# A change to a kernel

A Trainium2 kernel in raw Bass. Each change is traced through the code before it is run; then its result is given, and at the end why.

## The inputs

From the reference program:

~~~python
kernel_name = 'mk_adaln_ffn_d1_seqx_r2_8be9c0'
_drawn_inputs = setup_inputs
def setup_inputs(seed: int=0):
    np.random.seed(seed)
    _w = jnp.asarray
    def _rec_inputs():
        import jax
        import jax.numpy as jnp
        _rk = jax.random.key(seed)
        x = -7.109e-05 + 0.9999 * jax.random.normal(jax.random.fold_in(_rk, 1), (64, 128, 2048), jnp.float32)
        _lenS = 128 - jax.random.randint(jax.random.fold_in(_rk, 7), (64,), 0, max(1, 128 // 4) + 1, jnp.int32)
        _lenS2 = 128 - jax.random.randint(jax.random.fold_in(_rk, 8), (64,), 0, max(1, 128 // 4) + 1, jnp.int32)
        itok_B_0_15 = jax.random.randint(jax.random.fold_in(_rk, 11), (64,), 0, 16, jnp.int32)
        return (x, itok_B_0_15)
    x, itok_B_0_15 = _rec_inputs()
    def _L0_cond_setup():
        import jax, jax.numpy as jnp
        import numpy as np
        B, C, T = (64, 128, 2048)
        S, D = (16, 128)
        key = jax.random.key(seed)
        k1, k2, k3 = jax.random.split(key, 3)
        x = jax.random.normal(k1, (B, C, T), dtype=jnp.float32)
        condition = jax.random.randint(k2, (B,), 0, S, dtype=jnp.int64)
        bound = float(np.sqrt(6.0 / C))
        weights = jax.random.uniform(k3, (S, C, D), dtype=jnp.float32, minval=-bound, maxval=bound)
        return {'x': x, 'condition': condition, 'weights': weights}
    _L0_cond_all = _L0_cond_setup()
    _L0_cond_in = {k: v for k, v in _L0_cond_all.items() if k in ('weights',)}
    del _L0_cond_all
    def _L0_ffn_setup():
        import jax, jax.numpy as jnp
        import numpy as np
        K_TOP = 8
        key = jax.random.key(seed)
        k1, k2, k3 = jax.random.split(key, 3)
        B, S, H, E = (4, 2048, 2048, 64)
        hidden_states = jax.random.normal(k1, (B, S, H), dtype=jnp.float32)
        router_weight = jax.random.normal(k2, (E, H), dtype=jnp.float32)
        router_bias = jnp.zeros((E,), dtype=jnp.float32)
        expert_bias = jax.random.normal(k3, (E, H), dtype=jnp.float32) * 0.1
        return {'hidden_states': hidden_states, 'router_weight': router_weight, 'router_bias': router_bias, 'expert_bias': expert_bias}
    _L0_ffn_all = _L0_ffn_setup()
    _L0_ffn_in = {k: v for k, v in _L0_ffn_all.items() if k in ('router_weight', 'router_bias', 'expert_bias')}
    del _L0_ffn_all
    return {'x': x, 'itok_B_0_15': itok_B_0_15, 'L0_cond_weights': _L0_cond_in['weights'], 'L0_ffn_router_weight': _L0_ffn_in['router_weight'], 'L0_ffn_router_bias': _L0_ffn_in['router_bias'], 'L0_ffn_expert_bias': _L0_ffn_in['expert_bias']}
def setup_inputs(seed=0):
    import zlib
    import numpy as np
    out = dict(_drawn_inputs(seed))
    spreads = {'L0_ffn_router_bias': (0.0, 0.1)}
    factors = {}
    for name, (base, spread) in spreads.items():
        noise = np.random.default_rng([zlib.crc32(name.encode()), seed]).standard_normal(out[name].shape)
        drawn = base * np.exp(spread * noise) if base else spread * noise
        out[name] = jnp.asarray(drawn.astype(out[name].dtype))
    for name, factor in factors.items():
        out[name] = (out[name] * factor).astype(out[name].dtype)
    return out
~~~

## The kernel

This version passes the check below.

~~~python
from contextlib import ExitStack
import concourse.bass as bass
from concourse import mybir
F32 = mybir.dt.float32
F32R = mybir.dt.float32r
I32 = mybir.dt.int32
ALU = mybir.AluOpType
ACT = mybir.ActivationFunctionType
AX = mybir.AxisListType
P = 128
PIECE = 512
LOWEST = -3.0e38
XRING = 8
UNROLL = 4
def adaln_router(nc, x, condition, weights, router_weight, router_bias, expert_bias, out):
    B, C, T = x.shape
    S, _, D = weights.shape
    E = router_weight.shape[0]
    PIECES = T // PIECE
    SLOTS = 2 * PIECES
    BLOCKS = PIECE // P
    TB = T // P
    HALF = T // 2
    PH = PIECES // 2
    LOOPS = B // 2 // UNROLL - 1
    assert C == P and D == P and E == 64 and B % (2 * UNROLL) == 0 and PIECES == 4
    with ExitStack() as ctx:
        def sb(name, shape, dt=F32):
            return ctx.enter_context(nc.sbuf_tensor(name, shape, dt))
        def bank(name):
            return ctx.enter_context(nc.psum_tensor(name, [P, PIECE], F32))
        def sem(name):
            return ctx.enter_context(nc.semaphore(name))
        ident = sb("ident", [P, P])
        cond_sb = sb("cond_sb", [1, B], I32)
        bias_sb = sb("bias_sb", [P, E])
        router_hl = sb("router_hl", [P, TB, 2, E], F32R)
        expert_hl = sb("expert_hl", [P, T], F32R)
        w_all_hl = sb("w_all_hl", [P, 2, S, D], F32R)
        x_sb = sb("x_sb", [P, XRING, T])
        x_hi = sb("x_hi", [P, 2, T], F32R)
        x_lo = sb("x_lo", [P, 2, T], F32R)
        out_sb = sb("out_sb", [P, 2, T])
        w_sb = sb("w_sb", [P, 4, D])
        w_hl = sb("w_hl", [P, 8, 2, D], F32R)
        xt_hi = sb("xt_hi", [P, 2, BLOCKS, 2, P], F32R)
        xt_lo = sb("xt_lo", [P, 2, BLOCKS, 2, P], F32R)
        kept_t_hi = sb("kept_t_hi", [P, 2, 2, P], F32R)
        kept_t_lo = sb("kept_t_lo", [P, 2, 2, P], F32R)
        w_sum = sb("w_sum", [P, 2, 2])
        zt_sb = sb("zt_sb", [P, 2, P])
        z_sb = sb("z_sb", [P, 2, E])
        logits = sb("logits", [P, 2, E])
        rest = sb("rest", [P, 2, E])
        top8 = sb("top8", [P, 2, 8])
        neg_max = sb("neg_max", [P, 2])
        e_all = sb("e_all", [P, 2, E])
        e_rest = sb("e_rest", [P, 2, E])
        e_kept = sb("e_kept", [P, 2, E])
        sums = sb("sums", [P, 2, 2])
        inv_sums = sb("inv_sums", [P, 2, 2])
        kept_twice = sb("kept_twice", [P, 2, 2, E])
        w_all = out_sb[:, 0, :].rearrange("p (s d) -> p s d", s=S)
        expert_sb = out_sb[:, 1, :]
        router_sb = x_sb[0:E, XRING - 1, :]
        xt_ps = [bank(f"xt_ps{i}") for i in range(4)]
        p_ps = [bank(f"p_ps{i}") for i in range(2)]
        zt_ps = bank("zt_ps")
        scores_ps = bank("scores_ps")
        z_ps = scores_ps[:, 0:4 * E]
        logits_ps = scores_ps[:, 4 * E:6 * E]
        kept_t_ps = scores_ps[:, 0:2 * P]
        x_loaded = [sem(f"x_loaded{i}") for i in range(XRING)]
        first_half_loaded = [sem(f"first_half_loaded{i}") for i in range(2)]
        out_stored = [sem(f"out_stored{i}") for i in range(2)]
        router_loaded = sem("router_loaded")
        w_loaded = sem("w_loaded")
        expert_loaded = sem("expert_loaded")
        bias_loaded = sem("bias_loaded")
        cond_loaded = sem("cond_loaded")
        ident_zero = sem("ident_zero")
        ident_ready = sem("ident_ready")
        router_in_ps = sem("router_in_ps")
        router_hi_ready = sem("router_hi_ready")
        router_ready = sem("router_ready")
        expert_hi_ready = sem("expert_hi_ready")
        expert_ready = sem("expert_ready")
        w_all_hi_ready = sem("w_all_hi_ready")
        w_all_ready = sem("w_all_ready")
        x_lo_ready = sem("x_lo_ready")
        xt_in_ps = sem("xt_in_ps")
        xt_hi_ready = sem("xt_hi_ready")
        xt_lo_ready = sem("xt_lo_ready")
        p_ready = sem("p_ready")
        finished = sem("finished")
        routed = sem("routed")
        x_hi_ready = sem("x_hi_ready")
        w_hl_ready = sem("w_hl_ready")
        w_ready = sem("w_ready")
        zt_ready = sem("zt_ready")
        z_in_ps = sem("z_in_ps")
        z_ready = sem("z_ready")
        logits_in_ps = sem("logits_in_ps")
        logits_ready = sem("logits_ready")
        top8_ready = sem("top8_ready")
        rest_ready = sem("rest_ready")
        neg_max_ready = sem("neg_max_ready")
        exp_ready = sem("exp_ready")
        e_kept_ready = sem("e_kept_ready")
        inv_ready = sem("inv_ready")
        kept_ready = sem("kept_ready")
        w_sum_ready = sem("w_sum_ready")
        kept_t_in_ps = sem("kept_t_in_ps")
        kept_t_hi_ready = sem("kept_t_hi_ready")
        kept_t_ready = sem("kept_t_ready")
        def is_loop(m):
            return not isinstance(m, int)
        def wait(eng, s, value):
            if is_loop(value) or value > 0:
                eng.wait_ge(s, value)
        def steps(eng, step):
            for j in range(-UNROLL, 0):
                i = UNROLL + j
                step(0, j, True, i >= 1, i >= 2)
            with eng.Fori(0, LOOPS) as m:
                for j in range(UNROLL):
                    step(m, j, True, True, True)
            step(LOOPS, 0, False, True, True)
            step(LOOPS, 1, False, False, True)
        def first(m, o):
            return not is_loop(m) and 4 * m + o == 0
        def loads(m, o, r):
            return 16 * (m + (2 * o + r) // XRING + 1)
        block = ctx.enter_context(nc.Block())
        @block.sync
        def _(sp):
            def load(m, o, r):
                b = 8 * m + 2 * o + r
                wait(sp, finished, PIECES * (b - XRING + 1))
                place = (2 * o + r) % XRING
                sp.dma_start(x_sb[:, place, :], x[b, :, :]).then_inc(x_loaded[place], 16)
            def store(m, o, r):
                b = 8 * m + 2 * o + r
                for h in range(2):
                    sp.wait_ge(finished, PIECES * b + PH * (h + 1))
                    sp.dma_start(out[b, :, h * HALF:(h + 1) * HALF],
                                 out_sb[:, r, h * HALF:(h + 1) * HALF]).then_inc(out_stored[r], 16)
            sp.dma_start(router_sb, router_weight).then_inc(router_loaded, 16)
            for h, landed in ((0, first_half_loaded), (1, x_loaded)):
                for r in range(2):
                    cols = slice(h * HALF, (h + 1) * HALF)
                    sp.dma_start(x_sb[:, r, cols], x[r, :, cols]).then_inc(landed[r], 16)
            sp.dma_start(cond_sb[:, :], condition).then_inc(cond_loaded, 16)
            sp.dma_start(w_all, weights.rearrange("s c d -> c s d")).then_inc(w_loaded, 16)
            load(0, 1, 0)
            load(0, 1, 1)
            sp.dma_start(bias_sb[:, :], router_bias.to_broadcast([P, E])).then_inc(bias_loaded, 16)
            for r in range(2):
                sp.dma_start(expert_sb[r * E:(r + 1) * E, :], expert_bias).then_inc(expert_loaded, 16)
            load(0, 2, 0)
            load(0, 2, 1)
            sp.wait_ge(router_in_ps, 1)
            for r in range(2):
                load(0, 3, r)
                store(0, 0, r)
            with sp.Fori(0, LOOPS) as m:
                for i in range(UNROLL, 2 * UNROLL):
                    for r in range(2):
                        load(m, i, r)
                        store(m, i - 3, r)
            for o in range(1, UNROLL):
                for r in range(2):
                    store(LOOPS, o, r)
            for s in out_stored:
                sp.wait_ge(s, 16 * B)
        @block.tensor
        def _(pe):
            def transposes(m, o, v):
                r, n = v % 2, v // 2
                if first(m, o) and n == 0:
                    pe.wait_ge(first_half_loaded[r], 16)
                if n == (PH if first(m, o) else 0):
                    pe.wait_ge(x_loaded[(2 * o + r) % XRING], loads(m, o, r))
                wait(pe, xt_lo_ready, SLOTS * (4 * m + o) + v - 3)
                for q in range(BLOCKS):
                    c0 = n * PIECE + q * P
                    last = pe.transpose(xt_ps[v % 4][:, q * P:(q + 1) * P],
                                        x_sb[:, (2 * o + r) % XRING, c0:c0 + P], ident[:, :])
                last.then_inc(xt_in_ps, 1)
            def route(m, o, n):
                i = 4 * m + o
                if n == 0:
                    wait(pe, zt_ready, i)
                pe.wait_ge(xt_lo_ready, SLOTS * i + 2 * n + 2)
                for q in range(BLOCKS):
                    t = n * BLOCKS + q
                    for xt in (xt_hi, xt_lo):
                        last = pe.matmul(zt_ps[:, 0:2 * P],
                                         router_hl[:, t, :, :].rearrange("p a e -> p (a e)"),
                                         xt[:, n % 2, q, :, :].rearrange("p r c -> p (r c)"),
                                         start=(t == 0 and xt is xt_hi),
                                         stop=(t == TB - 1 and xt is xt_lo))
                last.then_inc(routed, 1)
            def turn_z(m, o):
                i = 4 * m + o
                wait(pe, kept_t_ready, i)
                wait(pe, logits_ready, i)
                pe.wait_ge(zt_ready, i + 1)
                for r in range(2):
                    last = pe.transpose(z_ps[:, r * 2 * E:(r + 1) * 2 * E], zt_sb[:, r, :], ident[:, :])
                last.then_inc(z_in_ps, 1)
            def score(m, o):
                i = 4 * m + o
                pe.wait_ge(w_ready, 2 * i + 2)
                pe.wait_ge(z_ready, i + 1)
                for r in range(2):
                    last = pe.matmul(logits_ps[:, r * E:(r + 1) * E], w_sb[:, (2 * o + r) % 4, :],
                                     z_sb[:, r, :], start=True, stop=True)
                last.then_inc(logits_in_ps, 1)
            def turn_kept(m, o):
                i = 4 * m + o
                pe.wait_ge(kept_ready, 2 * i + 2)
                for r in range(2):
                    last = pe.transpose(kept_t_ps[:, r * P:(r + 1) * P],
                                        kept_twice[:, r, :, :].rearrange("p a e -> p (a e)"), ident[:, :])
                last.then_inc(kept_t_in_ps, 1)
            def project(m, o, v):
                r, n = v // PIECES, v % PIECES
                b = 8 * m + 2 * o + r
                pe.wait_ge(x_lo_ready, PIECES * b + n + 1)
                wait(pe, finished, PIECES * b + n - 1)
                acc = p_ps[n % 2][:, :]
                cols = slice(n * PIECE, (n + 1) * PIECE)
                w = w_hl[:, (2 * o + r) % 8, :, :]
                if n == 0:
                    pe.wait_ge(w_hl_ready, b + 1)
                pe.matmul(acc, w[:, 0, :], x_hi[:, r, cols], start=True, stop=False)
                pe.matmul(acc, w[:, 0, :], x_lo[:, r, cols], start=False, stop=False)
                pe.matmul(acc, w[:, 1, :], x_hi[:, r, cols], start=False, stop=False)
                if v == 0:
                    pe.wait_ge(kept_t_ready, 4 * m + o + 1)
                pe.matmul(acc, kept_t_hi[:, o % 2, r, :], expert_hl[:, cols], start=False, stop=False)
                pe.matmul(acc, kept_t_lo[:, o % 2, r, :], expert_hl[:, cols],
                          start=False, stop=True).then_inc(p_ready, 1)
            pe.wait_ge(ident_ready, 1)
            pe.wait_ge(router_loaded, 16)
            for t in range(TB):
                q = t % (TB // 2)
                last = pe.transpose(p_ps[t // (TB // 2)][:, q * E:(q + 1) * E],
                                    router_sb[:, t * P:(t + 1) * P], ident[0:E, 0:E])
            last.then_inc(router_in_ps, 1)
            def step(m, j, new, mid, old):
                i = UNROLL + j
                for v in range(SLOTS):
                    if new:
                        transposes(m, i, v)
                    if mid and v == 3:
                        score(m, i - 1)
                    if mid and v == 7:
                        turn_kept(m, i - 1)
                    if old:
                        if i == 2 and v == 0:
                            pe.wait_ge(expert_ready, 1)
                        project(m, i - 2, v)
                    if mid and v == 1:
                        turn_z(m, i - 1)
                    if mid and v == 0:
                        route(m, i - 1, PIECES - 1)
                    if new and v in ((2, 4, 6) if old else (3, 5, 7)):
                        if i == 0 and v == 3:
                            pe.wait_ge(router_ready, 2)
                        route(m, i, v // 2 - 1)
            steps(pe, step)
        @block.scalar
        def _(act):
            def xt_high(m, o, v):
                r, n = v % 2, v // 2
                i = 4 * m + o
                act.wait_ge(xt_in_ps, SLOTS * i + v + 1)
                wait(act, routed, PIECES * i + n - 1)
                act.copy(xt_hi[:, n % 2, :, r, :],
                         xt_ps[v % 4][:, :].rearrange("p (q c) -> p q c", c=P)).then_inc(xt_hi_ready, 1)
            def x_high(m, o, r, h):
                b = 8 * m + 2 * o + r
                act.wait_ge(x_loaded[(2 * o + r) % XRING], loads(m, o, r))
                wait(act, p_ready, PIECES * (b - 1))
                cols = slice(h * HALF, (h + 1) * HALF)
                act.copy(x_hi[:, r, cols], x_sb[:, (2 * o + r) % XRING, cols]).then_inc(x_hi_ready, 1)
            def zt_copy(m, o):
                i = 4 * m + o
                act.wait_ge(routed, PIECES * (i + 1))
                act.copy(zt_sb[:, :, :], zt_ps[:, 0:2 * P].rearrange("p (r c) -> p r c", r=2)).then_inc(zt_ready, 1)
            def exponentials(m, o):
                i = 4 * m + o
                wait(act, inv_ready, i)
                act.wait_ge(neg_max_ready, i + 1)
                for r in range(2):
                    act.activation(e_all[:, r, :], logits[:, r, :], ACT.Exp, bias=neg_max[:, r:r + 1],
                                   accum_out=sums[:, 1, r:r + 1]).then_inc(exp_ready, 1)
                act.wait_ge(rest_ready, 2 * i + 2)
                for r in range(2):
                    act.activation(e_rest[:, r, :], rest[:, r, :], ACT.Exp,
                                   bias=neg_max[:, r:r + 1]).then_inc(exp_ready, 1)
            def kept_high(m, o):
                i = 4 * m + o
                wait(act, p_ready, SLOTS * (i - 1))
                act.wait_ge(kept_t_in_ps, i + 1)
                act.copy(kept_t_hi[:, o % 2, :, :],
                         kept_t_ps.rearrange("p (r c) -> p r c", r=2)).then_inc(kept_t_hi_ready, 1)
            def norm(m, o):
                i = 4 * m + o
                wait(act, kept_t_in_ps, i)
                act.wait_ge(inv_ready, i + 1)
                for r in range(2):
                    act.mul(kept_twice[:, r, :, :], e_kept[:, r, :].unsqueeze(1).to_broadcast([P, 2, E]),
                            inv_sums[:, 0, r:r + 1]).then_inc(kept_ready, 1)
                wait(act, finished, SLOTS * (i - 1))
                for r in range(2):
                    act.mul(w_sum[:, o % 2, r:r + 1], sums[:, 0, r:r + 1],
                            inv_sums[:, 1, r:r + 1]).then_inc(w_sum_ready, 1)
            act.wait_ge(router_in_ps, 1)
            for g in range(2):
                act.copy(router_hl[:, g * TB // 2:(g + 1) * TB // 2, 0, :],
                         p_ps[g][:, :].rearrange("p (t e) -> p t e", e=E)).then_inc(router_hi_ready, 1)
            def step(m, j, new, mid, old):
                i = UNROLL + j
                for v in range(SLOTS):
                    if i == 0 and v == 7:
                        act.wait_ge(w_loaded, 16)
                        act.copy(w_all_hl[:, 0, :, :], w_all).then_inc(w_all_hi_ready, 1)
                    if i == 1 and v == 4:
                        act.wait_ge(expert_loaded, 32)
                        act.copy(expert_hl[:, :], expert_sb).then_inc(expert_hi_ready, 1)
                    if mid and v == 1:
                        zt_copy(m, i - 1)
                    if new:
                        xt_high(m, i, v)
                    if mid and v == 6:
                        norm(m, i - 1)
                    if mid and v == 7:
                        kept_high(m, i - 1)
                    if old and v in (0, 2):
                        x_high(m, i - 2, 1, v // 2)
                    if mid and v in (5, 6):
                        x_high(m, i - 1, 0, v - 5)
                    if mid and v == 4:
                        exponentials(m, i - 1)
            steps(act, step)
        @block.vector
        def _(dve):
            def xt_low(m, o, v):
                r, n = v % 2, v // 2
                dve.wait_ge(xt_hi_ready, SLOTS * (4 * m + o) + v + 1)
                dve.tensor_tensor(xt_lo[:, n % 2, :, r, :], xt_ps[v % 4][:, :].rearrange("p (q c) -> p q c", c=P),
                                  xt_hi[:, n % 2, :, r, :].bitcast(F32), ALU.subtract).then_inc(xt_lo_ready, 1)
            def z_sum(m, o):
                dve.wait_ge(z_in_ps, 4 * m + o + 1)
                dve.tensor_reduce(z_sb[:, :, :], z_ps.rearrange("p (r a e) -> p r e a", r=2, a=2),
                                  AX.X, ALU.add).then_inc(z_ready, 1)
            def add_bias(m, o):
                i = 4 * m + o
                dve.wait_ge(logits_in_ps, i + 1)
                wait(dve, exp_ready, 4 * i)
                dve.tensor_tensor(logits[:, :, :], logits_ps.rearrange("p (r e) -> p r e", r=2),
                                  bias_sb[:, :].unsqueeze(1).to_broadcast([P, 2, E]),
                                  ALU.add).then_inc(logits_ready, 1)
            def top(m, o):
                for r in range(2):
                    dve.max(top8[:, r, :], logits[:, r, :]).then_inc(top8_ready, 1)
                dve.wait_ge(top8_ready, 2 * (4 * m + o) + 2)
                dve.tensor_scalar(neg_max[:, :], top8[:, :, 0], -1.0, None,
                                  ALU.mult).then_inc(neg_max_ready, 1)
                for r in range(2):
                    dve.match_replace(rest[:, r, :], top8[:, r, :], logits[:, r, :],
                                      LOWEST).then_inc(rest_ready, 1)
            def keep(m, o):
                i = 4 * m + o
                dve.wait_ge(exp_ready, 4 * i + 4)
                for r in range(2):
                    dve.scalar_tensor_tensor(e_kept[:, r, :], e_all[:, r, :], 1.0, e_rest[:, r, :],
                                             ALU.mult, ALU.subtract,
                                             accum_out=sums[:, 0, r:r + 1]).then_inc(e_kept_ready, 1)
                dve.wait_ge(e_kept_ready, 2 * i + 2)
                dve.reciprocal(inv_sums[:, :, :], sums[:, :, :]).then_inc(inv_ready, 1)
            def kept_low(m, o):
                dve.wait_ge(kept_t_hi_ready, 4 * m + o + 1)
                dve.tensor_tensor(kept_t_lo[:, o % 2, :, :],
                                  kept_t_ps.rearrange("p (r c) -> p r c", r=2),
                                  kept_t_hi[:, o % 2, :, :].bitcast(F32), ALU.subtract).then_inc(kept_t_ready, 1)
            def finish(m, o, v):
                r, n = v // PIECES, v % PIECES
                cols = slice(n * PIECE, (n + 1) * PIECE)
                if v == 0:
                    dve.wait_ge(w_sum_ready, 2 * (4 * m + o) + 2)
                if n == 0:
                    wait(dve, out_stored[r], 32 * (4 * m + o))
                dve.wait_ge(p_ready, SLOTS * (4 * m + o) + v + 1)
                dve.scalar_tensor_tensor(out_sb[:, r, cols], p_ps[n % 2][:, :], w_sum[:, o % 2, r:r + 1],
                                         x_sb[:, (2 * o + r) % XRING, cols],
                                         ALU.mult, ALU.add).then_inc(finished, 1)
            for g in range(2):
                dve.wait_ge(router_hi_ready, g + 1)
                dve.tensor_tensor(router_hl[:, g * TB // 2:(g + 1) * TB // 2, 1, :],
                                  p_ps[g][:, :].rearrange("p (t e) -> p t e", e=E),
                                  router_hl[:, g * TB // 2:(g + 1) * TB // 2, 0, :].bitcast(F32),
                                  ALU.subtract).then_inc(router_ready, 1)
            def step(m, j, new, mid, old):
                i = UNROLL + j
                for v in range(SLOTS):
                    if i == 1 and v == 0:
                        dve.wait_ge(w_all_hi_ready, 1)
                        dve.tensor_tensor(w_all_hl[:, 1, :, :], w_all, w_all_hl[:, 0, :, :].bitcast(F32),
                                          ALU.subtract).then_inc(w_all_ready, 1)
                    if i == 1 and v == 5:
                        dve.wait_ge(expert_hi_ready, 1)
                        dve.tensor_tensor(expert_hl[E:2 * E, :], expert_sb[E:2 * E, :],
                                          expert_hl[E:2 * E, :].bitcast(F32),
                                          ALU.subtract).then_inc(expert_ready, 1)
                    if new:
                        xt_low(m, i, v)
                    if mid and v == 7:
                        kept_low(m, i - 1)
                    if mid and v == 2:
                        z_sum(m, i - 1)
                    if mid and v == 3:
                        if i == 1:
                            dve.wait_ge(bias_loaded, 16)
                        add_bias(m, i - 1)
                        dve.wait_ge(logits_ready, 4 * m + i)
                    if mid and v == 5:
                        keep(m, i - 1)
                    if old:
                        if i == 2 and v == 0:
                            dve.wait_ge(w_all_ready, 1)
                            dve.wait_ge(expert_ready, 1)
                        finish(m, i - 2, v)
                    if mid and v == 3:
                        top(m, i - 1)
            steps(dve, step)
        @block.gpsimd
        def _(pool):
            pool.memset(ident[:, :], 0.0).then_inc(ident_zero, 1)
            pool.wait_ge(ident_zero, 1)
            pool.affine_select(out=ident[:, :], in_=ident[:, :], compare_op=ALU.not_equal, fill=1.0, base=0,
                               pattern=[[-1, P]], channel_multiplier=1).then_inc(ident_ready, 1)
            pool.wait_ge(cond_loaded, 16)
            pool.wait_ge(w_all_ready, 1)
            def pick_weights(m, o, r):
                b = 8 * m + 2 * o + r
                w = w_hl[:, (2 * o + r) % 8, :, :]
                wait(pool, p_ready, PIECES * (b - 7))
                s = pool.value_load(cond_sb[0:1, bass.ds(b, 1)], min_val=0, max_val=S - 1)
                pool.tensor_copy(w, w_all_hl[:, :, bass.ds(s, 1), :].rearrange("p h a d -> p h (a d)")
                                 .bitcast(F32)).then_inc(w_hl_ready, 1)
                pool.wait_ge(w_hl_ready, b + 1)
                wait(pool, logits_in_ps, 4 * m + o - 1)
                pool.tensor_tensor(w_sb[:, (2 * o + r) % 4, :], w[:, 0, :].bitcast(F32),
                                   w[:, 1, :].bitcast(F32), ALU.add).then_inc(w_ready, 1)
            def x_low(m, o, r):
                b = 8 * m + 2 * o + r
                for n in range(PIECES):
                    cols = slice(n * PIECE, (n + 1) * PIECE)
                    if n % PH == 0:
                        pool.wait_ge(x_hi_ready, 2 * b + n // PH + 1)
                    pool.tensor_tensor(x_lo[:, r, cols], x_sb[:, (2 * o + r) % XRING, cols],
                                       x_hi[:, r, cols].bitcast(F32), ALU.subtract).then_inc(x_lo_ready, 1)
            def step(m, j, new, mid, old):
                i = UNROLL + j
                if old:
                    x_low(m, i - 2, 1)
                if new:
                    for r in range(2):
                        pick_weights(m, i, r)
                if mid:
                    x_low(m, i - 1, 0)
            steps(pool, step)
_INS = ["x", "itok_B_0_15", "L0_cond_weights", "L0_ffn_router_weight", "L0_ffn_router_bias", "L0_ffn_expert_bias"]
def kernel(**inputs):
    import numpy as np
    import concourse.bacc as bacc
    from concourse.bass_utils import run_bass_kernel_spmd
    nc = bacc.Bacc("TRN2", target_bir_lowering=False, num_devices=1)
    arrays, aps = {}, []
    for name in _INS:
        a = np.ascontiguousarray(inputs[name])
        if a.ndim == 1:
            a = a.reshape(1, -1)
        arrays[name] = a
        aps.append(nc.dram_tensor(name, a.shape, mybir.dt.from_np(a.dtype), kind="ExternalInput").ap())
    shape = inputs["x"].shape
    aps.append(nc.dram_tensor("out", shape, F32, kind="ExternalOutput").ap())
    adaln_router(nc, *aps)
    r = run_bass_kernel_spmd(nc, [arrays], core_ids=[0])
    return r.results[0]["out"]
~~~

## The check

Each version is built for the chip and then run in the instruction-level simulator with its race detector on. The run must end, and the outputs must be finite and agree with the reference within bounds. A version can fail by a data race, a semaphore race, a deadlock, NaN or inf, wrong values, a read of memory that it has not written, or a refusal by the build. The simulator fills memory that was never written with NaN and refuses most reads of bytes that still belong to an earlier tile.

## Change 1, to the kernel above

~~~diff
--- before.py
+++ after.py
@@ -12,6 +12,7 @@
 LOWEST = -3.0e38
 XRING = 8
 UNROLL = 4
+RELAID = 2
 def adaln_router(nc, x, condition, weights, router_weight, router_bias, expert_bias, out):
     B, C, T = x.shape
     S, _, D = weights.shape
@@ -22,6 +23,9 @@
     TB = T // P
     HALF = T // 2
     PH = PIECES // 2
+    PLAIN = PIECES - RELAID
+    RUN = RELAID * P
+    GROUPS = C // 32
     LOOPS = B // 2 // UNROLL - 1
     assert C == P and D == P and E == 64 and B % (2 * UNROLL) == 0 and PIECES == 4
     with ExitStack() as ctx:
@@ -38,6 +42,7 @@
         expert_hl = sb("expert_hl", [P, T], F32R)
         w_all_hl = sb("w_all_hl", [P, 2, S, D], F32R)
         x_sb = sb("x_sb", [P, XRING, T])
+        x_turn = sb("x_turn", [P, 2, 2, GROUPS, RUN])
         x_hi = sb("x_hi", [P, 2, T], F32R)
         x_lo = sb("x_lo", [P, 2, T], F32R)
         out_sb = sb("out_sb", [P, 2, T])
@@ -72,6 +77,7 @@
         kept_t_ps = scores_ps[:, 0:2 * P]
         x_loaded = [sem(f"x_loaded{i}") for i in range(XRING)]
         first_half_loaded = [sem(f"first_half_loaded{i}") for i in range(2)]
+        x_turn_loaded = [sem(f"x_turn_loaded{i}") for i in range(2)]
         out_stored = [sem(f"out_stored{i}") for i in range(2)]
         router_loaded = sem("router_loaded")
         w_loaded = sem("w_loaded")
@@ -89,6 +95,7 @@
         w_all_ready = sem("w_all_ready")
         x_lo_ready = sem("x_lo_ready")
         xt_in_ps = sem("xt_in_ps")
+        relaid_in_ps = sem("relaid_in_ps")
         xt_hi_ready = sem("xt_hi_ready")
         xt_lo_ready = sem("xt_lo_ready")
         p_ready = sem("p_ready")
@@ -145,8 +152,18 @@
                     sp.wait_ge(finished, PIECES * b + PH * (h + 1))
                     sp.dma_start(out[b, :, h * HALF:(h + 1) * HALF],
                                  out_sb[:, r, h * HALF:(h + 1) * HALF]).then_inc(out_stored[r], 16)
+            x_pairs = x.rearrange("(i r) (g c) t -> i c (r g) t", r=2, c=32)
+            def load_turned(m, o):
+                i = 4 * m + o
+                wait(sp, relaid_in_ps, 2 * RELAID * (i - 1))
+                for a in range(GROUPS):
+                    t0 = PLAIN * PIECE + a * RUN
+                    sp.dma_start(x_turn[32 * a:32 * (a + 1), o % 2, :, :, :].rearrange("p r g s -> p (r g) s"),
+                                 x_pairs[i, :, :, t0:t0 + RUN]).then_inc(x_turn_loaded[o % 2], 16)
             sp.dma_start(router_sb, router_weight).then_inc(router_loaded, 16)
             for h, landed in ((0, first_half_loaded), (1, x_loaded)):
+                if h == 1:
+                    load_turned(0, 0)
                 for r in range(2):
                     cols = slice(h * HALF, (h + 1) * HALF)
                     sp.dma_start(x_sb[:, r, cols], x[r, :, cols]).then_inc(landed[r], 16)
@@ -154,19 +171,25 @@
             sp.dma_start(w_all, weights.rearrange("s c d -> c s d")).then_inc(w_loaded, 16)
             load(0, 1, 0)
             load(0, 1, 1)
+            load_turned(0, 1)
             sp.dma_start(bias_sb[:, :], router_bias.to_broadcast([P, E])).then_inc(bias_loaded, 16)
             for r in range(2):
                 sp.dma_start(expert_sb[r * E:(r + 1) * E, :], expert_bias).then_inc(expert_loaded, 16)
             load(0, 2, 0)
             load(0, 2, 1)
+            load_turned(0, 2)
             sp.wait_ge(router_in_ps, 1)
             for r in range(2):
                 load(0, 3, r)
+                if r == 0:
+                    load_turned(0, 3)
                 store(0, 0, r)
             with sp.Fori(0, LOOPS) as m:
                 for i in range(UNROLL, 2 * UNROLL):
                     for r in range(2):
                         load(m, i, r)
+                        if r == 0:
+                            load_turned(m, i)
                         store(m, i - 3, r)
             for o in range(1, UNROLL):
                 for r in range(2):
@@ -177,6 +200,8 @@
         def _(pe):
             def transposes(m, o, v):
                 r, n = v % 2, v // 2
+                if n >= PLAIN:
+                    return
                 if first(m, o) and n == 0:
                     pe.wait_ge(first_half_loaded[r], 16)
                 if n == (PH if first(m, o) else 0):
@@ -246,8 +271,13 @@
             pe.wait_ge(router_loaded, 16)
             for t in range(TB):
                 q = t % (TB // 2)
-                last = pe.transpose(p_ps[t // (TB // 2)][:, q * E:(q + 1) * E],
-                                    router_sb[:, t * P:(t + 1) * P], ident[0:E, 0:E])
+                if t < PLAIN * BLOCKS:
+                    block_of_router = router_sb[:, t * P:(t + 1) * P]
+                else:
+                    j = t - PLAIN * BLOCKS
+                    block_of_router = router_sb[:, PLAIN * PIECE:T].rearrange(
+                        "e (a j k) -> e j a k", a=GROUPS, k=32)[:, j, :, :]
+                last = pe.transpose(p_ps[t // (TB // 2)][:, q * E:(q + 1) * E], block_of_router, ident[0:E, 0:E])
             last.then_inc(router_in_ps, 1)
             def step(m, j, new, mid, old):
                 i = UNROLL + j
@@ -276,7 +306,10 @@
             def xt_high(m, o, v):
                 r, n = v % 2, v // 2
                 i = 4 * m + o
-                act.wait_ge(xt_in_ps, SLOTS * i + v + 1)
+                if n < PLAIN:
+                    act.wait_ge(xt_in_ps, 2 * PLAIN * i + v + 1)
+                else:
+                    act.wait_ge(relaid_in_ps, 2 * RELAID * i + v - 2 * PLAIN + 1)
                 wait(act, routed, PIECES * i + n - 1)
                 act.copy(xt_hi[:, n % 2, :, r, :],
                          xt_ps[v % 4][:, :].rearrange("p (q c) -> p q c", c=P)).then_inc(xt_hi_ready, 1)
@@ -353,6 +386,15 @@
                 dve.wait_ge(xt_hi_ready, SLOTS * (4 * m + o) + v + 1)
                 dve.tensor_tensor(xt_lo[:, n % 2, :, r, :], xt_ps[v % 4][:, :].rearrange("p (q c) -> p q c", c=P),
                                   xt_hi[:, n % 2, :, r, :].bitcast(F32), ALU.subtract).then_inc(xt_lo_ready, 1)
+            def relay(m, o, v):
+                r, k = v % 2, v // 2 - PLAIN
+                i = 4 * m + o
+                if v == 2 * PLAIN:
+                    dve.wait_ge(x_turn_loaded[o % 2], 16 * GROUPS * (2 * m + o // 2 + 1))
+                wait(dve, xt_lo_ready, SLOTS * i + v - 3)
+                dve.transpose(xt_ps[v % 4][:, :].rearrange("p (q g c) -> p q g c", g=GROUPS, c=32),
+                              x_turn[:, o % 2, r, :, k * P:(k + 1) * P].rearrange("p g (q c) -> p q g c", c=32)
+                              ).then_inc(relaid_in_ps, 1)
             def z_sum(m, o):
                 dve.wait_ge(z_in_ps, 4 * m + o + 1)
                 dve.tensor_reduce(z_sb[:, :, :], z_ps.rearrange("p (r a e) -> p r e a", r=2, a=2),
@@ -436,6 +478,8 @@
                         finish(m, i - 2, v)
                     if mid and v == 3:
                         top(m, i - 1)
+                    if new and 2 * PLAIN <= v + 2 < SLOTS:
+                        relay(m, i, v + 2)
             steps(dve, step)
         @block.gpsimd
         def _(pool):
~~~

### Trace

1. The diff, hunk by hunk:
   - Constants: `RELAID=2`, `PLAIN=2`, `RUN=256`, `GROUPS=4`.
   - SBUF: `x_turn` [128, 2, 2, 4, 256] fp32.
   - Semaphores: `x_turn_loaded[2]`, `relaid_in_ps`.
   - Sync: `load_turned`, called for pairs 0 to 3 in the prologue and once per pair in the loop, each time four DMAs.
   - Tensor: `transposes` returns for n >= 2, and the router transposes for t >= 8 take a strided block.
   - Scalar: `xt_high` splits its wait between `xt_in_ps` and `relaid_in_ps`.
   - Vector: `relay` writes `xt_ps[v % 4]` for slots 4 to 7, issued at the end of steps v = 2 to 5.

2. Space. The large old buffers are x_sb 65536, x_hi, x_lo, out_sb and w_all_hl at 16384 each, router_hl, expert_hl, w_hl, xt_hi and xt_lo at 8192 each, w_sb 2048 and kept_t_hi/lo 4096. The small ones bring the total to about 184440 bytes. Adding 2·2·4·256·4 = 16384 gives 200824, against about 208 KiB = 212992. The margin is 12 KB. PSUM stays at 8 banks.

3. Does the source view exist? `x.rearrange("(i r) (g c) t -> i c (r g) t", r=2, c=32)` has r stride 128·2048 and g stride 32·2048 with count 4, so 4·32·2048 equals the r stride and (r g) is one dim of 8. The source is [32, 8, 256]. The destination `x_turn[32a:32a+32, o%2]` with (r g) of stride 256 is [32, 8, 256]. Partitions come only from dim 0, and the last dim is contiguous. Pair i peaks at 4·6+7 = 31, the last of 32.

4. What does the Vector transpose produce? Partition 32a+p of `x_turn` holds channel 32g+p at time 1024+256a+s. The input view is [P, q, g, c] at s = 128k+32q+c. The Trainium skill's VectorE page states that this transpose works on independent 32×32 blocks. Each block (q, g) of quadrant a therefore gives output partition 32a+c, column q·128+32g+p = x[channel 32g+p, time 1024+256a+128k+32q+c]. Columns are in channel order, so only the time order inside the contraction changes.

5. Does the router follow that order? For t = 8+j, the view "e (a j k) -> e j a k" with a=4, k=32 has j = 8 values, and block j puts time 1024+256a+32j+k in row 32a+k. `route` uses t = 4n+q, so j = 4(n-2)+q = 4k+q, and 32j = 128k+32q. The times match on every row, including j=7 (k=1, q=3). The sum over time is complete: a 4 × j 8 × 32 = 1024.

6. Operand legality. The relay reads SBUF and writes fp32 to PSUM, a 4-byte dtype that VectorE may write; both shapes are [128, 4, 4, 32], three free dims, start partition 0, output of one bank. The speed table lists this transpose as going to SBUF, yet the PSUM page allows VectorE 4-byte writes. The router operand [64, 4, 32] keeps dim 0 as partitions and has two element dims, 128 columns in all. Whether the builder insists on flat shapes for either call is not shown; that stays a residual risk.

7. Bank reuse, relay side. relay(4) writes bank 0, last used by slot 0. It waits `xt_lo_ready >= 8i+1`: slot 0's `xt_low` finished, which followed `xt_high(0)` and the Tensor transpose. relay(7) waits 8i+4, so slot 3 is done. Its neighbour `xt_low` reads another bank on the same engine, and its own later reader waits `xt_hi_ready`, itself behind `relaid_in_ps`.

8. Bank reuse, Tensor side. The next pair's slot 0 waits 8(i+1)-3 = 8i+5, meaning `xt_low(4)` completed, hence relay(4) and `xt_high(4)` too. Slot 3 waits 8i+8. No two engines meet in an `xt_ps` bank.

9. Counts in `xt_high`. Pair 0: v=0..3 wait `xt_in_ps` 1..4, and v=4..7 wait `relaid_in_ps` 1..4. Pair 5: v=0 waits 21 after 20 from earlier pairs; v=4 waits 21 as well. Pair 31, v=7: 128, the total of 32·4. Each semaphore has a single incrementing engine for these.

10. `x_turn` loads. Pair i uses half o%2, with target 64·(2m+o//2+1): pairs 0,1 → 64; 2,3 → 128; m=0 o=4 → 192; pair 31 → 64·16 = 1024. Can another pair's DMA increments fill the count? Pair i+2 starts only after `relaid_in_ps >= 4(i+1)`, so all relays of pair i are finished, and its first relay had already waited for all four DMAs. Each target is the full sum of what can be issued, so the race is closed, as is the write over data still being read.

11. Waits removed with the Tensor transposes. For pair 0 the `x_loaded` wait at n==PH is now never reached. Tensor reads only columns 0 to 1023 there, covered by `first_half_loaded`. Who else reads the rest? `x_high` waits `x_loaded` itself, and for the first half it comes after `xt_high`, which follows the Tensor wait. Pool and `finish` follow through `x_hi_ready`, `x_lo_ready` and `p_ready`. Later pairs keep the n==0 wait. `route` and `project` have their own waits.

12. Deadlock in the prologue? `load_turned(0, 2)` waits `relaid_in_ps >= 4` before `load(0,3)`. Pair 0's relays finish in Vector step 0 and need x pair 0, the router and turned pair 0, all issued already. `load_turned(0, 3)` waits 8: pair 1's relays in Vector step 1 come after the waits on `w_all_hi_ready`, bias, expert and the exponentials, whose DMAs are all issued earlier, and no `finish` runs at step 1. It is issued before `store(0,0,0)`, which needs step 2, so step 3 gets its data.

13. Deadlock in the loop? For pair i, Sync has passed store(i-4, 1), finished in Vector step i-2, and waits for pair i-2's relays, also in step i-2. Then it waits store(i-3), finished in step i-1, after issuing turned pair i. Nothing needs step i.

14. Deadlock within a step? Scalar v=4 needs relay(4), at Vector v=2 after `finish(2)`, which needs project v=2 and nothing from Scalar v=4. Vector v=5 `keep` needs the exponentials at Scalar v=4, which need `top` at Vector v=3; relay(7) follows and serves Scalar v=7. Scalar v=5 and v=6 need relay(5) and relay(6), at Vector v=3 and 4. Tensor route n=2 at v=6 needs `xt_low(5)`, Vector v=5. The order has no cycle. The last two steps have new False and relay nothing, matching the 32 pairs.

15. Weighing: the riskiest new access is the Vector write into `xt_ps[v % 4]`, closed by `wait(dve, xt_lo_ready, SLOTS * i + v - 3)` with Tensor's mirror wait. Layouts agree and no cycle was found. What remains is a builder refusal of the multi-dim transpose operands. The forecast is a pass.

Verdict before the run: it passes the check (chance of passing: 84 in 100).

### Result

The version was refused by the build.

~~~text
AssertionError: matmul: the stationary operand (lhsT) lowers to [[16384, 64], [256, 4], [1, 32]], which must be a [K, M] pattern with exactly one free dimension (got 3 dims including the partition dim); slice or rearrange lhsT so its free dims merge (the compiler back end: "RHS AP can only have one free dimension")
  line 536, in kernel: adaln_router(nc, *aps)
  line 199, in adaln_router: @block.tensor
  line 280, in _: last = pe.transpose(p_ps[t // (TB // 2)][:, q * E:(q + 1) * E], block_of_router, ident[0:E, 0:E])
~~~

## Trying a fix

The message names the stationary operand of a Tensor transpose: [[16384, 64], [256, 4], [1, 32]]. At t = 8, `block_of_router` becomes "e (a j k) -> e j a k" with j fixed: 64 partitions, then 4 groups 256 columns apart, then 32 adjacent columns. As 32 steps of 1 do not reach 256, the two free dims cannot merge, and lhsT may have only one. The added `else` branch sets this off; step 6 of the trace left such a refusal open. With `relay` as it is, the repair must give row 32a+k of block j the router time 1024+256a+32j+k while the operand has only one free dim. Loading the router in that order does so: a DMA may scatter runs of 32. One DMA per group keeps both sides at three dims, and `router_loaded` must then count five DMAs.

~~~diff
--- before.py
+++ after.py
@@ -161,5 +161,11 @@
                     sp.dma_start(x_turn[32 * a:32 * (a + 1), o % 2, :, :, :].rearrange("p r g s -> p (r g) s"),
                                  x_pairs[i, :, :, t0:t0 + RUN]).then_inc(x_turn_loaded[o % 2], 16)
-            sp.dma_start(router_sb, router_weight).then_inc(router_loaded, 16)
+            sp.dma_start(router_sb[:, 0:PLAIN * PIECE], router_weight[:, 0:PLAIN * PIECE]).then_inc(router_loaded, 16)
+            router_turned = router_sb[:, PLAIN * PIECE:T].rearrange("e (j a k) -> e a j k", a=GROUPS, k=32)
+            for a in range(GROUPS):
+                t0 = PLAIN * PIECE + a * RUN
+                sp.dma_start(router_turned[:, a, :, :],
+                             router_weight[:, t0:t0 + RUN].rearrange("e (j k) -> e j k", k=32)
+                             ).then_inc(router_loaded, 16)
             for h, landed in ((0, first_half_loaded), (1, x_loaded)):
                 if h == 1:
@@ -269,14 +275,9 @@
                           start=False, stop=True).then_inc(p_ready, 1)
             pe.wait_ge(ident_ready, 1)
-            pe.wait_ge(router_loaded, 16)
+            pe.wait_ge(router_loaded, 16 * (GROUPS + 1))
             for t in range(TB):
                 q = t % (TB // 2)
-                if t < PLAIN * BLOCKS:
-                    block_of_router = router_sb[:, t * P:(t + 1) * P]
-                else:
-                    j = t - PLAIN * BLOCKS
-                    block_of_router = router_sb[:, PLAIN * PIECE:T].rearrange(
-                        "e (a j k) -> e j a k", a=GROUPS, k=32)[:, j, :, :]
-                last = pe.transpose(p_ps[t // (TB // 2)][:, q * E:(q + 1) * E], block_of_router, ident[0:E, 0:E])
+                last = pe.transpose(p_ps[t // (TB // 2)][:, q * E:(q + 1) * E],
+                                    router_sb[:, t * P:(t + 1) * P], ident[0:E, 0:E])
             last.then_inc(router_in_ps, 1)
             def step(m, j, new, mid, old):
~~~

Every router block is again 128 adjacent columns, so the transpose has one free dim. Column 1024+128j+32a+k receives time 1024+256a+32j+k, the order `relay` produces. The wait for 80 equals all five DMAs' increments, and the ring slot is still reloaded only after `router_in_ps`. No space is added. The main risk is the Vector block, likely not reached by the refused build: its multi-dim transpose into PSUM may be refused or read differently. Chance of passing: 72 in 100.

The patched version passed the check.

The run confirms that the router blocks now build and that the router's time order agrees with `relay`; the multi-dim Vector transposes into PSUM also passed. The patched version was not run on a chip. The patch cures the fault and keeps the change whole. It gives up the single router load: five DMAs must land before the first router transpose, and half of each router row now arrives in runs of 32.

## Why change 1 failed

A transpose computes `in.T @ identity` and a matmul `lhsT.T @ rhs`, as the Trainium skill's TensorE page states, so the data being transposed is the stationary operand. The limit of one free dimension on it comes from the message. Before the change these lines were protected because each router block was `router_sb[:, t * P:(t + 1) * P]`, 128 adjacent columns.

On a chip. The build refuses this version, so no program exists and nothing reaches a chip.

The trace in hindsight. Step 6 went wrong. It wrote that the router operand "keeps dim 0 as partitions and has two element dims", then left "Whether the builder insists on flat shapes for either call is not shown". It treated a Vector operand and a TensorE stationary operand as the same question and never asked which matmul role the transposed data takes. Step 15 kept the refusal as the remaining risk, yet forecast a pass. It also called the Vector write into `xt_ps[v % 4]` the riskiest new access, and that write passed in the patched version. The runs separate the two calls: the router view was refused, and the three free dims of `relay` were accepted.

The printed code gave a warning. Every stationary operand of the passing kernel has one free dimension, among them `router_sb[:, t * P:(t + 1) * P]`, `w[:, 0, :]`, and the two-dimensional ones flattened by `.rearrange("p a e -> p (a e)")`, which works because those dims are contiguous. The new block is the first whose dims cannot merge.

Step 5 matched the time order, which the patched version keeps, but said nothing about whether the operand could be encoded.

To carry over. When a change feeds a strided view to a TensorE transpose or as `lhsT`, write out its steps and counts and check that the free dims merge into one. If the repair reorders the contraction, check that the other operand's producer uses the same order.
